# A change to a kernel

A Trainium2 kernel in raw Bass. Each change is traced through the code before it is run; then its result is given, and at the end why.

## The inputs

From the reference program:

~~~python
kernel_name = 'mk_hybrid_d1_jaxref_r8_5a811f'
~~~

The reference program's inputs, by name, type and shape:

~~~text
L0_attn_a_u: float32 [16, 256, 128]
L0_attn_a_w_in: float32 [128, 384]
L0_attn_a_b_in: float32 [384]
L0_attn_a_sf_w: float32 [384, 3]
L0_attn_a_sf_b: float32 [384]
L0_attn_a_f_w1: float32 [3, 64]
L0_attn_a_f_b1: float32 [64]
L0_attn_a_freq1: float32 [64]
L0_attn_a_f_w2: float32 [64, 64]
L0_attn_a_f_b2: float32 [64]
L0_attn_a_freq2: float32 [64]
L0_attn_a_f_w3: float32 [64, 64]
L0_attn_a_f_b3: float32 [64]
L0_attn_a_freq3: float32 [64]
L0_attn_a_f_wout: float32 [64, 128]
L0_attn_a_filt_bias: float32 [128]
L0_attn_a_w_out: float32 [128, 128]
L0_attn_a_b_out: float32 [128]
L0_attn_b_w_attn: float32 [128, 384]
L0_attn_b_w_proj: float32 [128, 128]
L0_ffn_gate_w: float32 [128, 8]
L0_ffn_sh_gate: float32 [128, 256]
L0_ffn_sh_up: float32 [128, 256]
L0_ffn_sh_down: float32 [256, 128]
L0_ffn_rt_gate: float32 [8, 128, 256]
L0_ffn_rt_up: float32 [8, 128, 256]
L0_ffn_rt_down: float32 [8, 256, 128]
~~~

## The kernel

This version passes the check below. Parts that the changes do not touch are left out, as marked.

~~~python
from contextlib import ExitStack
import numpy as np
import concourse.bass as bass
from concourse import mybir
F32 = mybir.dt.float32
BF16 = mybir.dt.bfloat16
I32 = mybir.dt.int32
U32 = mybir.dt.uint32
ALU = mybir.AluOpType
ACT = mybir.ActivationFunctionType
AX = mybir.AxisListType
P = 128
B, L, D = 16, 256, 128
TILES = B * L // P
PAIR = 4
PAIRS = TILES // PAIR
PT = PAIR * P
NF = 512
TAU = NF // P
SB = L // P
FB = NF // 2 // P
ORDER = 64
E = 8
# ... lines 24 to 26 left out
RING = 4
RT = -(-(TILES + E - 1) // RING) * RING
# ... lines 29 to 34 left out
ROUND = 1.5 * 2.0 ** 23
TWO_PI_HI = 6.28125
TWO_PI_LO = 2 * np.pi - TWO_PI_HI
PI_BELOW = 3.1415925
def packed(columns):
    at, where = 0, {}
# ... lines 41 to 51 left out
FILTER, FILTER_N = packed([("f_w2", ORDER), ("f_w3", ORDER), ("f_wout", D), ("f_vectors", 6)])
def shape_constants():
# ... lines 54 to 58 left out
    decay = np.exp(-t[:, None] * rates[None]) + 0.05
# ... lines 60 to 63 left out
    dft = np.stack([cos, sin], 1)
# ... lines 65 to 78 left out
def wait(eng, sem, value):
    if not isinstance(value, int) or value > 0:
        eng.wait_ge(sem, value)
def hybrid_block(nc, x, weights, filter_weights, f_w1, filt_bias, b_out, rt_gate, rt_up, rt_down,
                 tables, positions, out, phases=4):
    with ExitStack() as ctx:
# ... lines 85 to 88 left out
        bank = [ctx.enter_context(nc.psum_tensor(f"bank{i}", [P, 512], F32)) for i in range(8)]
# ... lines 90 to 102 left out
        decay = table("decay", "p (t d) -> p t d", t=TAU)
        dft = table("dft", "p (t c f) -> p t c f", t=TAU, c=2)
# ... lines 105 to 109 left out
        taps = weight("taps", "p (g k) -> p g k", g=3)
        b_in_sb, sf_b_sb = weight("b_in"), weight("sf_b")
        shared_gate, shared_up = weight("sh_gate"), weight("sh_up")
        shared_down = weight("sh_down", "p (i d) -> p i d", i=IB)
        f_w2_sb, f_w3_sb, f_wout_sb, f_vec = (filter_sb[:, a:b] for a, b in FILTER.values())
        positions_sb = sb("positions_sb", [3, NF])
        f_w1_sb = sb("f_w1_sb", [3, ORDER])
        filt_bias_row = sb("filt_bias_row", [1, D])
# ... lines 118 to 133 left out
        x_loaded = [sem(f"x_loaded{n}") for n in range(3)]
        filter_loaded = sem("filter_loaded")
        tables_loaded = [sem(f"tables_loaded{n}") for n in range(3)]
        weights_loaded = sem("weights_loaded")
# ... lines 138 to 141 left out
        class Norm:
            def __init__(self, name, n):
# ... lines 144 to 151 left out
                self.copied = sem(f"{name}_copied")
# ... lines 153 to 156 left out
        def norm_stats(dve, ln, k, added=None):
            n = ln.n
            if added is not None:
                dve.wait_ge(added, k + 1)
            wait(dve, ln.aggr, k)
            hold_vector(dve)
            for j in range(n):
                dve.bn_stats(stats[:, j, :], residual[:, bass.ds(k * n + j, 1), :]).then_inc(ln.bn, 1)
            dve.wait_ge(ln.bn, n * (k + 1))
            wait(dve, ln.normed, n * k)
            hold_vector(dve)
            for j in range(n):
                last = dve.bn_aggr(step_stats[:, j, :], stats[:, j, :])
            last.then_inc(ln.aggr, 1)
        def norm_rstd(pool, ln, k):
            n = ln.n
            pool.wait_ge(ln.aggr, k + 1)
            pool.tensor_tensor(step_rstd[:, 0:n], step_stats[:, 0:n, 1], eps_tile[:, 0:n], ALU.add).then_inc(ln.eps, 1)
            pool.wait_ge(ln.eps, k + 1)
            pool.tensor_tensor(step_rstd[:, 0:n], step_rstd[:, 0:n], neg_half[:, 0:n], ALU.pow).then_inc(ln.rstd, 1)
        def norm_apply(dve, ln, k):
            n = ln.n
            dve.wait_ge(ln.rstd, k + 1)
            wait(dve, ln.turned, k)
            for j in range(n):
                t = bass.ds(k * n + j, 1)
                dve.tensor_scalar(normed[:, j, :], residual[:, t, :], step_stats[:, j, 0:1], step_rstd[:, j:j + 1],
                                  ALU.subtract, ALU.mult).then_inc(ln.normed, 1)
        def keep_stats(dve, ln, tiles, k, added):
            at = k * tiles
# ... lines 187 to 189 left out
            for j in range(tiles):
                dve.bn_stats(stats[:, j, :], residual[:, bass.ds(at + j, 1), :]).then_inc(ln.bn, 1)
# ... lines 192 to 200 left out
        def norm_turn(pe, ln, k, into):
            n = ln.n
            pe.wait_ge(ln.normed, n * (k + 1))
            wait(pe, ln.copied, k)
# ... lines 205 to 207 left out
        ln_c = Norm("conv_ln", PAIR)
        spectrum = sb("spectrum", [P, 3, FB, D])
        filter_h = sb("filter_h", [ORDER, NF])
        filter_a = sb("filter_a", [ORDER, NF])
        filter_r = sb("filter_r", [ORDER, NF])
        filter_k = sb("filter_k", [P, TAU, D])
        conv_bias = sb("conv_bias", [P, 3])
        conv_edge = sb("conv_edge", [P, 3, 2])
        edge_tmp = sb("edge_tmp", [P, 3, 2])
# ... lines 217 to 222 left out
        flt = sem("flt")
        flt_pe = sem("flt_pe")
        flt_act = sem("flt_act")
        edges_made = sem("edges_made")
# ... lines 227 to 233 left out
        c_value_copied = sem("c_value_copied")
# ... lines 235 to 264 left out
        cmp_e = sb("cmp_e", [P, RT, E - 1])
        tile_expert_f = sb("tile_expert_f", [P, RT])
        tile_expert = sb("tile_expert", [P, RT], I32)
# ... lines 268 to 270 left out
        row_in = sb("row_in", [P, RING, D])
        row_in_t = sb("row_in_t", [P, RING, P])
        row_silu = sb("row_silu", [P, RING, I])
        row_act = sb("row_act", [P, RING, I])
        row_act_t = sb("row_act_t", [P, RING, IB, P])
        row_out = sb("row_out", [P, RING, D])
        normed_all = wide[:]
        class Experts:
            def __init__(self, name, stat_steps):
# ... lines 280 to 294 left out
                self.row_in = [s(f"row_in{r}") for r in range(RING)]
# ... lines 296 to 301 left out
                self.act_copied = s("act_copied")
                self.row_down = s("row_down")
                self.row_out = s("row_out")
                self.row_stored = [s(f"row_stored{r}") for r in range(RING)]
# ... lines 306 to 314 stand in the diff
            steps = n_items // ring
            last_whole = steps - 1 - -(-most // ring)
            def body(i, limit=None):
                for r in range(ring):
                    for lead, part in parts:
                        if limit is None or ring * i + r + lead < limit:
                            part(i + (r + lead) // ring, (r + lead) % ring)
            body(0)
            with eng.Fori(1, last_whole + 1) as i:
# ... lines 324 to 329 stand in the diff
        qk = silu_sh
        q_by_head = prod[:].rearrange("p (r a) (b t) -> p r (a b) t", r=2, b=2)
        v_aug = sb("v_aug", [P, 2, AT, HEADS, HC])
        scores_odd = sb("scores_odd", [P, AT * HEADS * P])
# ... lines 334 to 370 left out
        filter_loads = [(filter_sb[:], filter_weights), (positions_sb[:], positions), (f_w1_sb[:], f_w1),
                        (filt_bias_row[:], filt_bias.rearrange("(a d) -> a d", a=1))]
        table_parts = (0, TABLES["decay"][1], TABLES["inverse_dft"][1], TABLES_N)
# ... lines 374 to 377 left out
        def routed_io(sp, m):
            def load(i, r):
                wait(sp, m.row_turned, RING * i + r - RING + 1)
                sp.dma_start(row_in[:, r, :], sorted_rows[bass.ds((RING * i + r) * P, P), :]
                             ).then_inc(m.row_in[r], 16)
            sp.wait_ge(m.sent, 16 * TILES)
# ... lines 384 to 389 stand in the diff
            a, b = table_parts[1:3]
            sp.dma_start(tables_sb[:, a:b], tables[:, a:b]).then_inc(tables_loaded[1], 16)
            for dst, src in expert_loads:
                sp.dma_start(dst, src).then_inc(loaded_experts, 16)
            sp.wait_ge(const_made, 7)
            sp.dma_start(sorted_rows.rearrange("(t p) d -> p t d", p=P),
                         zeros[:, 0:D].unsqueeze(1).to_broadcast([P, RT, D])).then_inc(zero_rows_stored, 16)
            if phases >= 2:
                routed_io(sp, moe[0])
            if phases >= 4:
                routed_io(sp, moe[1])
            if phases in (1, 3):
                sp.wait_ge(c_added if phases == 1 else a_added, PAIRS if phases == 1 else B)
            for k in range(PAIRS):
                if phases in (2, 4):
                    sp.wait_ge(moe[phases // 2 - 1].summed, k + 1)
                sp.dma_start(out_v[:, k * PAIR:(k + 1) * PAIR, :], residual[:, k * PAIR:(k + 1) * PAIR, :]
                             ).then_inc(stored, 16)
            sp.wait_ge(stored, 16 * PAIRS)
            sp.wait_ge(zero_rows_stored, 16)
            sp.wait_ge(loaded_experts, 16 * len(expert_loads))
            sp.wait_ge(tables_loaded[2], 16)
# ... lines 412 to 417 left out
        def fetch_rows(pool, m):
            for r in range(RING):
                pool.wait_ge(m.row_stored[r], 16 * (RT // RING))
# ... lines 421 to 424 left out
        def experts_pool(pool, m):
            pool.wait_ge(m.ln.kept, m.stat_steps)
            pool.tensor_tensor(rstd[:], mean_var[:, :, 1], eps_tile[:], ALU.add).then_inc(m.ln.eps, 1)
# ... lines 428 to 432 left out
        def _(pool):
# ... lines 434 to 437 left out
            pool.memset(v_aug[:], 0.0).then_inc(const_made, 1)
            pool.memset(state[:], 0.0).then_inc(const_made, 1)
            pool.memset(eps_tile[:], LN_EPS).then_inc(const_made, 1)
            pool.wait_ge(const_made, 7)
# ... lines 442 to 447 stand in the diff
                pool.tensor_tensor(spect_y[:, 0, :], prod[:, 0, :], prod[:, 1, :], ALU.subtract).then_inc(c_spect, 1)
                pool.wait_ge(c_prod, 4 * k + 4)
                pool.tensor_tensor(spect_y[:, 1, :], prod[:, 2, :], prod[:, 3, :], ALU.add).then_inc(c_spect, 1)
            def out_bias(k):
                pool.wait_ge(ln_c.normed, PAIR * (k + 1))
                here = residual[:, bass.ds(k * PAIR, PAIR), :]
# ... lines 454 to 469 stand in the diff
            if phases < 3:
                return
            def clear_future(t):
                def part(i, r):
                    b = 2 * i + r
                    for n in range(2):
                        pool.wait_ge(a_copied, 4 * b + 2 * t + n + 1)
                        wait(pool, a_cleared, 4 * b + 2 * t + n - 3)
                        hold_gpsimd(pool, 2 * t + n)
                        s = scores[r][:, t, (2 * n + 1) * GROUPS:(2 * n + 2) * GROUPS, :]
                        pool.affine_select(out=s, in_=s, compare_op=ALU.is_ge, fill=0.0, base=0,
                                           pattern=[[0, GROUPS], [1, P]], channel_multiplier=-1).then_inc(a_cleared, 1)
                return part
            pipelined(pool, [(4, lambda i, r: norm_rstd(pool, ln_a, 2 * i + r)), (2, clear_future(0)),
# ... lines 484 to 487 left out
        def mm(pe, out_, lhsT, rhs, start=True, stop=True, **kw):
            return pe.matmul(out_, lhsT, rhs, start=start, stop=stop, **kw)
        def experts_pe(pe, m):
            def turn(i, r):
                k = 2 * i + r
                pe.wait_ge(m.ln.normed, PAIR * (k + 1))
                wait(pe, m.ln.copied, k - 1)
# ... lines 495 to 497 left out
            def gate(i, r):
                k = 2 * i + r
                pe.wait_ge(m.ln.copied, k + 1)
                for j in range(PAIR):
                    last = mm(pe, bank[1][:, bass.ds((k * PAIR + j) * E, E)], normed_t[:, j * P:(j + 1) * P],
                              gate_sb)
                last.then_inc(m.logits, 1)
            pipelined(pe, [(1, turn), (0, gate)], PAIRS, 2)
            pe.wait_ge(m.route, 7)
            all_chosen = chosen_b[:].rearrange("p t e -> p (t e)")
            mm(pe, bank[2][:, 0:TILES * E], before_b[:], all_chosen)
            mm(pe, bank[3][:, 0:TILES * E], ones_b[:], all_chosen).then_inc(m.counted, 1)
            def up(i, r):
                k = 2 * i + r
                pe.wait_ge(m.kept, k + 1)
                for b in range(IB):
                    wait(pe, m.act, IB * (k - 1) + b + 1)
                    mm(pe, bank[4 + b][:], shared_gate[:, b * P:(b + 1) * P], normed_all[:, bass.ds(k * PT, PT)])
                    mm(pe, bank[6 + b][:], shared_up[:, b * P:(b + 1) * P], normed_all[:, bass.ds(k * PT, PT)]
                       ).then_inc(m.up, 1)
            def down(i, r):
# ... lines 519 to 521 left out
                for j in range(PAIR):
                    for b in range(IB):
                        last = mm(pe, bank[1][:, j * P:(j + 1) * P], act_sh[:, r, b, j * P:(j + 1) * P],
# ... lines 525 to 527 left out
            pipelined(pe, [(1, up), (0, down)], PAIRS, 2)
# ... lines 529 to 531 left out
            def expert_of(i, r):
                return pe.value_load(tile_expert[0:1, bass.ds(RING * i + r, 1)], min_val=0, max_val=E - 1)
            def expert_columns(e, at, n):
                return experts[:, bass.ds(e * WE + at, n)]
# ... lines 536 to 538 left out
            def row_up(i, r):
                e = up_expert[0]
                pe.wait_ge(m.row_copied, RING * i + r + 1)
                mm(pe, bank[2 + r][:], row_in_t[:, r, :], expert_columns(e, 0, 2 * I)).then_inc(m.row_up, 1)
            def act_turn(i, r):
                pe.wait_ge(m.row_act, RING * i + r + 1)
# ... lines 545 to 547 left out
            def row_down(i, r):
                e = expert_of(i, r)
                pe.wait_ge(m.act_copied, RING * i + r + 1)
                wait(pe, m.row_out, RING * i + r)
                for b in range(IB):
                    last = mm(pe, bank[7][:, 0:D], row_act_t[:, r, b, :], expert_columns(e, 2 * I + b * D, D),
                              start=(b == 0), stop=(b == IB - 1))
                last.then_inc(m.row_down, 1)
            pe.wait_ge(m.route, 8)
            pe.wait_ge(m.added, PAIRS)
# ... lines 558 to 592 stand in the diff
            def forward(k):
                pe.wait_ge(c_value_copied, k + 1)
                wait(pe, c_prod, 4 * k)
                v = value_t[:].rearrange("p (b s) d -> p s b d", s=SB)
                for c in range(2):
                    for f in range(FB):
                        o = bank[4 + c][:, f * 2 * D:(f + 1) * 2 * D].rearrange("p (b d) -> p b d", b=2)
                        for s in range(SB):
                            last = mm(pe, o, dft[:, s, c, f * P:(f + 1) * P], v[:, s, :, :],
                                      start=(s == 0), stop=(s == SB - 1))
                    last.then_inc(c_forward, 1)
            def inverse(k):
                pe.wait_ge(c_spect, 2 * k + 2)
                wait(pe, c_gated, k)
                y = spect_y[:].rearrange("p c (f b d) -> p c f b d", f=FB, b=2)
                for b in range(2):
                    for c in range(2):
                        for f in range(FB):
                            last = mm(pe, bank[6][:, b * L:(b + 1) * L], y[:, c, f, b, :], inverse_dft[:, c, f, :],
                                      start=(c == 0 and f == 0), stop=(c == 1 and f == FB - 1))
                last.then_inc(c_inverse, 1)
            def project_out(k):
                pe.wait_ge(c_gated, k + 1)
                wait(pe, c_added, k)
                for j in range(PAIR):
                    last = mm(pe, bank[7][:, j * P:(j + 1) * P], gated[:, j * P:(j + 1) * P], w_out_sb)
                last.then_inc(c_out, 1)
# ... lines 620 to 645 stand in the diff
            pe.wait_ge(const_made, 9)
            pe.wait_ge(tables_loaded[2], 16)
            experts_pe(pe, moe[0])
            if phases < 3:
# ... lines 650 to 653 left out
            def att_project(i, r):
                b = 2 * i + r
                pe.wait_ge(ln_a.copied, b + 1)
                wait(pe, a_relu, b)
                mm(pe, bank[1][:, 0:L], w_attn_sb[:, 0:D], normed_t[:, 0:L])
                mm(pe, bank[1][:, L:2 * L], w_attn_sb[:, D:2 * D], normed_t[:, 0:L]).then_inc(a_proj, 1)
                for t in range(AT):
                    last = mm(pe, bank[0][:, t * D:(t + 1) * D], normed_t[:, t * P:(t + 1) * P],
# ... lines 662 to 668 left out
            def att_scores(t):
                def part(i, r):
                    b = 2 * i + r
                    pe.wait_ge(a_by_head, b + 1)
                    for g in range(GROUPS):
                        wait(pe, a_copied if g % 2 else a_masked, 4 * b + 2 * t + g // 2)
                        rows_g = slice(32 * g, 32 * g + 32)
                        mm(pe, bank[4 + g % 2][:].rearrange("p (h q) -> p h q", h=GROUPS),
                           qk[rows_g, r, L + t * P:L + (t + 1) * P], q_by_head[rows_g, r, :, t * P:(t + 1) * P]
                           ).then_inc(a_score, 1)
                return part
            def att_state(i, r):
# ... lines 681 to 683 left out
                mm(pe, bank[3][:, 2 * P:2 * P + HEADS * HV].rearrange("p (h e) -> p h e", e=HV), k_tok[:],
# ... lines 685 to 702 left out
            def att_y_back(t):
                def part(i, r):
                    b = 2 * i + r
                    pe.wait_ge(a_y_rows, b + 1)
                    wait(pe, a_y, 2 * b + t)
                    for g in range(GROUPS):
                        last = pe.transpose(bank[2][:, g * P:(g + 1) * P], y_rows[:, t, g, :], ident)
                    last.then_inc(a_y_back, 1)
# ... lines 711 to 734 left out
        def experts_act(act, m):
            def keep(i, r):
# ... lines 737 to 740 left out
                copy(act, normed_t[:], bank[2 * r][:]).then_inc(m.ln.copied, 1)
            pipelined(act, [(0, keep)], PAIRS, 2)
# ... lines 743 to 746 left out
            with act.Fori(0, PAIRS) as k:
# ... lines 748 to 751 left out
            def row_copy(i, r):
                act.wait_ge(m.row_turned, RING * i + r + 1)
                wait(act, m.row_up, RING * i + r - RING + 1)
                copy(act, row_in_t[:, r, :], bank[0][:, 0:P]).then_inc(m.row_copied, 1)
            def row_silu_(i, r):
                act.wait_ge(m.row_up, RING * i + r + 1)
                wait(act, m.row_act, RING * i + r - RING + 1)
                act.activation(row_silu[:, r, :], bank[2 + r][:, 0:I], ACT.Silu).then_inc(m.row_silu, 1)
            def act_copy(i, r):
                act.wait_ge(m.act_turned, RING * i + r + 1)
                wait(act, m.row_down, RING * i + r - RING + 1)
                copy(act, row_act_t[:, r, :, :].rearrange("p b t -> p (b t)"), bank[6][:, 0:I]
                     ).then_inc(m.act_copied, 1)
            def row_store(i, r):
                act.wait_ge(m.row_out, RING * i + r + 1)
                act.dma_start(sorted_out[bass.ds((RING * i + r) * P, P), :], row_out[:, r, :]
                              ).then_inc(m.row_stored[r], 16)
# ... lines 769 to 775 stand in the diff
            act.dma_start(b_out_all[:], b_out.rearrange("(a d) -> a d", a=1).to_broadcast([P, D])
# ... lines 777 to 785 stand in the diff
                copy(act, normed_t[:], bank[0][:]).then_inc(ln_c.copied, 1)
            def copy_value(k):
                act.wait_ge(c_value_turned, k + 1)
                wait(act, c_forward, 2 * k)
                copy(act, value_t[:].rearrange("p j d -> p (j d)"), bank[0][:]).then_inc(c_value_copied, 1)
            def tap2(k):
                act.wait_ge(c_proj, k + 1)
                for g in range(3):
                    if g:
                        wait(act, c_value, k)
                        dst = conv_xv[:, g - 1, :]
                    else:
# ... lines 798 to 811 stand in the diff
            if phases < 3:
                return
            def att_normed(i, r):
                b = 2 * i + r
                act.wait_ge(ln_a.turned, b + 1)
                wait(act, a_vproj, b)
                copy(act, normed_t[:, 0:L], bank[0][:, 0:L]).then_inc(ln_a.copied, 1)
# ... lines 819 to 845 left out
            def att_scores_copy(t):
                def part(i, r):
                    b = 2 * i + r
                    for n in range(2):
                        g = 2 * n + 1
                        act.wait_ge(a_score, AT * GROUPS * b + t * GROUPS + g + 1)
                        wait(act, a_y_mm, b - 1)
                        copy(act, scores[r][:, t, g * GROUPS:(g + 1) * GROUPS, :].rearrange("p h q -> p (h q)"),
                             bank[5][:]).then_inc(a_copied, 1)
# ... lines 855 to 872 left out
        def experts_dve(dve, m):
            dve.wait_ge(m.ln.rstd, 1)
            def apply_kept(i, r):
                k = 2 * i + r
                wait(dve, m.ln.turned, k - 1)
                for j in range(PAIR):
                    t = bass.ds(k * PAIR + j, 1)
                    dve.tensor_scalar(normed_of[r][:, j, :], residual[:, t, :], mean_var[:, t, 0], rstd[:, t],
                                      ALU.subtract, ALU.mult).then_inc(m.ln.normed, 1)
# ... lines 882 to 888 left out
            def then(ins):
                step[0] += 1
                ins.then_inc(m.route, 1)
# ... lines 892 to 901 left out
        def route_rest(dve, m, step, then, bc):
            dve.wait_ge(m.counted, 1)
            tmp = sem_steps
            def t2(ins):
                tmp[1] += 1
                ins.then_inc(tmp[0], 1)
# ... lines 908 to 930 left out
            t2(dve.tensor_tensor(best[:], rstd[:], score[:], ALU.mult))
            if m is moe[0]:
                dve.wait_ge(zero_rows_stored, 16)
        def experts_main(dve, m):
            def gate_up(i, r):
                k = 2 * i + r
                for b in range(IB):
                    dve.wait_ge(m.silu, IB * k + b + 1)
                    wait(dve, m.down, k - 1)
                    dve.tensor_tensor(act_sh[:, r, b, :], silu_sh[:, b, :], bank[6 + b][:], ALU.mult
                                      ).then_inc(m.act, 1)
            def add_shared(i, r):
# ... lines 943 to 945 left out
                dve.tensor_tensor(here, here, bank[1][:].rearrange("p (j d) -> p j d", j=PAIR), ALU.add
                                  ).then_inc(m.added, 1)
            def scale_rows(i, r):
                k = 2 * i + r
                for j in range(PAIR):
                    t = bass.ds(k * PAIR + j, 1)
                    dve.tensor_scalar(rows[:, t, :], residual[:, t, :], mean_var[:, t, 0], best[:, t],
                                      ALU.subtract, ALU.mult).then_inc(m.rows, 1)
# ... lines 954 to 956 left out
            pipelined(dve, [(3, scale_rows), (1, gate_up), (0, add_shared_after)], PAIRS, 2)
            def row_gate_up(i, r):
                dve.wait_ge(m.row_silu, RING * i + r + 1)
                wait(dve, m.act_turned, RING * i + r - RING + 1)
                dve.tensor_tensor(row_act[:, r, :], row_silu[:, r, :], bank[2 + r][:, I:2 * I], ALU.mult).then_inc(m.row_act, 1)
            def row_result(i, r):
                dve.wait_ge(m.row_down, RING * i + r + 1)
                wait(dve, m.row_stored[r], 16 * i)
                dve.tensor_copy(row_out[:, r, :], bank[7][:, 0:D]).then_inc(m.row_out, 1)
            pipelined(dve, [(2, row_gate_up), (0, row_result)])
        def add_routed(dve, m, k, n):
            dve.wait_ge(m.back, 16 * TILES)
            here, got = (a[:, bass.ds(k * n, n), :] for a in (residual, rows))
            dve.tensor_tensor(here, here, got, ALU.add).then_inc(m.summed, 1)
# ... lines 971 to 1024 stand in the diff
                for g in range(3):
                    dve.wait_ge(c_tap2, 3 * k + g + 1)
                    dst = seqs(conv_xv[:, g - 1, :] if g else gates[:, bass.ds(k * PT, PT)])
                    src = seqs(bank[1 + g][:])
                    dve.tensor_tensor(dst[:, :, 0:2], dst[:, :, 0:2],
                                      conv_edge[:, g, :].unsqueeze(1).to_broadcast([P, 2, 2]), ALU.add
                                      ).then_inc(c_edge, 1)
                    dve.wait_ge(c_edge, 3 * k + g + 1)
                    dve.scalar_tensor_tensor(dst[:, :, 1:L], src[:, :, 0:L - 1], taps[:, g, 1:2], dst[:, :, 1:L],
                                             ALU.mult, ALU.add).then_inc(c_tap1, 1)
                    dve.wait_ge(c_tap1, 3 * k + g + 1)
                    dve.scalar_tensor_tensor(dst[:, :, 2:L], src[:, :, 0:L - 2], taps[:, g, 0:1], dst[:, :, 2:L],
                                             ALU.mult, ALU.add).then_inc(c_conv, 1)
                dve.wait_ge(c_conv, 3 * k + 3)
                wait(dve, c_value_turned, k)
                dve.tensor_tensor(value_c[:], conv_xv[:, 0, :], conv_xv[:, 1, :], ALU.mult).then_inc(c_value, 1)
            def products(k):
                wait(dve, c_spect, 2 * k)
                for n, (c, part) in enumerate(((0, 0), (1, 1), (1, 2), (0, 1))):
                    dve.wait_ge(c_forward, 2 * k + c + 1)
                    dve.tensor_tensor(
                        prod[:, n, :].rearrange("p (f b d) -> p f b d", f=FB, b=2),
                        bank[4 + c][:].rearrange("p (f b d) -> p f b d", f=FB, b=2),
                        spectrum[:, part, :, :].unsqueeze(2).to_broadcast([P, FB, 2, D]), ALU.mult).then_inc(c_prod, 1)
            def gate(k):
                dve.wait_ge(c_inverse, k + 1)
                wait(dve, c_out, k)
                dve.tensor_tensor(gated[:], bank[6][:], gates[:, bass.ds(k * PT, PT)], ALU.mult).then_inc(c_gated, 1)
            def add_conv(k):
                dve.wait_ge(c_out, k + 1)
                dve.wait_ge(c_bias, k + 1)
                here = residual[:, bass.ds(k * PAIR, PAIR), :]
                dve.tensor_tensor(here, here, bank[7][:].rearrange("p (j d) -> p j d", j=PAIR), ALU.add
# ... lines 1058 to 1090 stand in the diff
            dve.wait_ge(tables_loaded[2], 16)
            dve.wait_ge(const_made, 9)
            def experts_vector(m):
                route_rest(dve, m, *experts_dve(dve, m))
# ... lines 1095 to 1097 left out
            if phases < 3:
                with dve.Fori(0, PAIRS) as k:
                    add_routed(dve, moe[0], k, PAIR)
                return
            def att_in(i, r):
                b = 2 * i + r
                add_routed(dve, moe[0], b, AT)
                norm_stats(dve, ln_a, b, moe[0].summed)
            def att_feature_sum(i, r):
# ... lines 1107 to 1109 left out
                dve.scalar_tensor_tensor(qk[:, r, :], att_exp, 1.0, att_relu, ALU.min, ALU.add).then_inc(a_qk, 1)
            def att_mask(t):
                def part(i, r):
                    b = 2 * i + r
                    for n in range(2):
                        g = 2 * n
                        dve.wait_ge(a_score, AT * GROUPS * b + t * GROUPS + g + 1)
                        wait(dve, a_y_mm, b - 1)
                        dve.tensor_tensor(scores[r][:, t, g * GROUPS:(g + 1) * GROUPS, :],
                                          bank[4][:].rearrange("p (h q) -> p h q", h=GROUPS),
                                          causal.unsqueeze(1).to_broadcast([P, GROUPS, P]), ALU.mult
                                          ).then_inc(a_masked, 1)
                return part
            def att_state(i, r):
# ... lines 1124 to 1126 left out
                dve.tensor_tensor(state[:, r, :, 0:HV],
                                  bank[3][:, 2 * P:2 * P + HEADS * HV].rearrange("p (h e) -> p h e", e=HV),
                                  own_head.rearrange("p (h e) -> p h e", e=HV), ALU.mult).then_inc(a_state, 1)
            def att_divide(t):
                def part(i, r):
                    b = 2 * i + r
                    dve.wait_ge(a_y_back, 2 * b + t + 1)
                    y = bank[2][:].rearrange("p (h e) -> p h e", e=HC)
                    here = den[:, t * HEADS:(t + 1) * HEADS]
                    wait(dve, a_y, 2 * b + t - 1)
                    dve.tensor_scalar(here, y[:, :, HD], ATT_EPS, None, ALU.add).then_inc(a_den, 1)
                    dve.wait_ge(a_den, 4 * b + 2 * t + 1)
                    dve.reciprocal(here, here).then_inc(a_den, 1)
                    dve.wait_ge(a_den, 4 * b + 2 * t + 2)
                    wait(dve, a_y_turned, b)
                    dve.tensor_tensor(att_y[:, t, :].rearrange("p (h e) -> p h e", e=HD), y[:, :, 0:HD],
                                      here.unsqueeze(2).to_broadcast([P, HEADS, HD]), ALU.mult).then_inc(a_y, 1)
# ... lines 1144 to 1160 left out
FLT_LAYER = 6
FLT_K = 3 * FLT_LAYER + 2
FLT_SPECTRUM = FLT_K + 5
# ... lines 1164 to 1196 left out
~~~

## The check

Each version is built for the chip and then run in the instruction-level simulator with its race detector on. The run must end, and the outputs must be finite and agree with the reference within bounds. A version can fail by a data race, a semaphore race, a deadlock, NaN or inf, wrong values, a read of memory that it has not written, or a refusal by the build. The simulator fills memory that was never written with NaN and refuses most reads of bytes that still belong to an earlier tile. The race detector takes semaphore waits and drains, with what follows from them, as order. Queue order serves between TensorE's matmuls and transposes, except in the row-tile case below; on another engine it does not order a compute instruction's write after an earlier compute instruction's read, whatever the distance. It also counts as data races, when nothing orders them, two engines on one PSUM bank and 32-partition quadrant, reads included; two matmuls from different row tiles of one tiling mode into one bank and quadrant; and two Pool instructions in which different Q7 cores both read or both write the same 16 partitions, the cores being counted from each operand's start partition. A wait on an engine's compute instruction covers its earlier compute instructions. Most reads of SBUF or PSUM bytes last written under another tensor's name are refused, padding included.

## Change 1, to the kernel above

~~~diff
--- before.py
+++ after.py
@@ -306,9 +306,11 @@
                 self.back = s("back")
                 self.summed = s("summed")
         moe = [Experts("moe0", PAIRS), Experts("moe1", B)]
-        def pipelined(eng, parts, n_items=RT, ring=RING):
+        def pipelined(eng, parts, n_items=RT, ring=RING, before=None):
             most = max(lead for lead, _ in parts)
             for n in range(-most, 0):
+                if before and n in before:
+                    before[n]()
                 for lead, part in parts:
                     if n + lead >= 0:
                         part((n + lead) // ring, (n + lead) % ring)
@@ -324,6 +326,8 @@
                 body(i)
             for i in range(last_whole + 1, steps):
                 body(i, n_items)
+        def each(part):
+            return lambda i, r: part(i)
         AT = 2
         ln_a = Norm("att_ln", AT)
         att_exp, att_relu = conv_xv[:, 0, :], conv_xv[:, 1, :]
@@ -384,6 +388,7 @@
             pipelined(sp, [(0, load)])
         @block.sync
         def _(sp):
+            sp.dma_start(*filter_loads[0]).then_inc(filter_loaded, 16)
             for n in range(3):
                 a, b = x_parts[n:n + 2]
                 sp.dma_start(residual[:, a:b, :], x_v[:, a:b, :]).then_inc(x_loaded[n], 16)
@@ -442,6 +447,8 @@
             pool.memset(v_aug[:].rearrange("p r t h e -> p (r t h) e")[:, :, HD:HV], 1.0).then_inc(const_made, 1)
             pool.affine_select(out=before_b[:], in_=ones_b[:], compare_op=ALU.is_gt, fill=0.0, base=0,
                                pattern=[[1, P]], channel_multiplier=-1).then_inc(const_made, 1)
+            def norm_rstd_c(k):
+                norm_rstd(pool, ln_c, k)
             def spectrum_sums(k):
                 wait(pool, c_inverse, k)
                 pool.wait_ge(c_prod, 4 * k + 2)
@@ -454,16 +461,7 @@
                 pool.tensor_tensor(here, here, b_out_all[:].rearrange("p (a d) -> p a d", a=1).to_broadcast(
                     [P, PAIR, D]), ALU.add).then_inc(c_bias, 1)
             pool.wait_ge(weights_loaded, 32)
-            norm_rstd(pool, ln_c, 0)
-            norm_rstd(pool, ln_c, 1)
-            out_bias(0)
-            with pool.Fori(0, PAIRS - 2) as k:
-                spectrum_sums(k)
-                norm_rstd(pool, ln_c, k + 2)
-                out_bias(k + 1)
-            spectrum_sums(PAIRS - 2)
-            out_bias(PAIRS - 1)
-            spectrum_sums(PAIRS - 1)
+            pipelined(pool, [(3, each(norm_rstd_c)), (2, each(out_bias)), (1, each(spectrum_sums))], PAIRS, 1)
             if phases < 2:
                 return
             experts_pool(pool, moe[0])
@@ -558,35 +556,37 @@
             pipelined(pe, [(2, load_expert), (0, act_turn), (2, row_up), (3, row_turn), (0, row_down)])
         @block.tensor
         def _(pe):
-            pe.wait_ge(filter_loaded, 16 * len(filter_loads))
-            mm(pe, bank[0][0:ORDER, :], f_w1_sb[:], positions_sb[:]).then_inc(flt_pe, 1)
-            for n, w in enumerate((f_w2_sb, f_w3_sb)):
-                pe.wait_ge(flt_act, n + 1)
-                mm(pe, bank[0][0:ORDER, :], w, filter_h[:]).then_inc(flt_pe, 1)
-            pe.wait_ge(flt_act, 3)
-            for t in range(TAU):
-                last = mm(pe, bank[1][:, t * D:(t + 1) * D], filter_h[:, t * P:(t + 1) * P], f_wout_sb)
-            last.then_inc(flt_pe, 1)
-            pe.wait_ge(flt, FLT_K)
-            pe.wait_ge(tables_loaded[0], 16)
-            pe.wait_ge(tables_loaded[1], 16)
-            pe.wait_ge(weights_loaded, 32)
-            for c in range(2):
-                for f in range(FB):
-                    at = (c * FB + f) * D
-                    for t in range(TAU):
-                        last = mm(pe, bank[2][:, at:at + D], dft[:, t, c, f * P:(f + 1) * P], filter_k[:, t, :],
-                                  start=(t == 0), stop=(t == TAU - 1))
-            last.then_inc(flt_pe, 1)
+            def filter_network():
+                pe.wait_ge(filter_loaded, 16 * len(filter_loads))
+                mm(pe, bank[4][0:ORDER, :], f_w1_sb[:], positions_sb[:]).then_inc(flt_pe, 1)
+                for n, w in enumerate((f_w2_sb, f_w3_sb)):
+                    pe.wait_ge(flt_act, n + 1)
+                    mm(pe, bank[4][0:ORDER, :], w, filter_h[:]).then_inc(flt_pe, 1)
+                pe.wait_ge(flt_act, 3)
+                for t in range(TAU):
+                    last = mm(pe, bank[5][:, t * D:(t + 1) * D], filter_h[:, t * P:(t + 1) * P], f_wout_sb)
+                last.then_inc(flt_pe, 1)
+            def filter_spectrum():
+                pe.wait_ge(flt, FLT_K)
+                pe.wait_ge(tables_loaded[1], 16)
+                for c in range(2):
+                    for f in range(FB):
+                        at = (c * FB + f) * D
+                        for t in range(TAU):
+                            last = mm(pe, bank[6][:, at:at + D], dft[:, t, c, f * P:(f + 1) * P], filter_k[:, t, :],
+                                      start=(t == 0), stop=(t == TAU - 1))
+                last.then_inc(flt_pe, 1)
             def project(k):
                 pe.wait_ge(ln_c.copied, k + 1)
+                if isinstance(k, int) and k == 0:
+                    pe.wait_ge(weights_loaded, 32)
                 wait(pe, c_conv, 3 * k)
                 for g in range(3):
                     last = mm(pe, bank[1 + g][:], w_in_sb[:, g * D:(g + 1) * D], normed_t[:])
                 last.then_inc(c_proj, 1)
             def turn_value(k):
                 pe.wait_ge(c_value, k + 1)
-                pe.wait_ge(ln_c.copied, k + 1)
+                pe.wait_ge(ln_c.copied, min(k + 3, PAIRS) if isinstance(k, int) else k + 3)
                 for j in range(PAIR):
                     last = pe.transpose(bank[0][:, j * P:(j + 1) * P], value_c[:, j * P:(j + 1) * P], ident)
                 last.then_inc(c_value_turned, 1)
@@ -620,26 +620,14 @@
             def conv_turn(k):
                 wait(pe, c_value_copied, k)
                 norm_turn(pe, ln_c, k, bank[0])
-            pe.wait_ge(flt, FLT_SPECTRUM)
-            conv_turn(0)
-            project(0)
-            turn_value(0)
-            conv_turn(1)
-            forward(0)
-            project(1)
-            inverse(0)
-            with pe.Fori(1, PAIRS - 1) as k:
-                turn_value(k)
-                conv_turn(k + 1)
-                forward(k)
-                project_out(k - 1)
-                project(k + 1)
-                inverse(k)
-            turn_value(PAIRS - 1)
-            forward(PAIRS - 1)
-            project_out(PAIRS - 2)
-            inverse(PAIRS - 1)
-            project_out(PAIRS - 1)
+            def first_turn():
+                pe.wait_ge(tables_loaded[0], 16)
+            def spectrum_first():
+                filter_spectrum()
+                pe.wait_ge(flt, FLT_SPECTRUM)
+            pipelined(pe, [(1, each(turn_value)), (2, each(project)), (0, each(inverse)), (1, each(forward)),
+                           (0, each(project_out)), (3, each(conv_turn))], PAIRS, 1,
+                      {-3: first_turn, -2: filter_network, -1: spectrum_first})
             if phases < 2:
                 return
             pe.wait_ge(loaded_experts, 16 * len(expert_loads))
@@ -769,7 +757,7 @@
             pipelined(act, [(1, act_copy), (3, row_silu_), (4, row_copy), (0, row_store)])
         @block.scalar
         def _(act):
-            for dst, src in filter_loads:
+            for dst, src in filter_loads[1:]:
                 act.dma_start(dst, src).then_inc(filter_loaded, 16)
             act.dma_start(tables_sb[:, 0:table_parts[1]], tables[:, 0:table_parts[1]]).then_inc(tables_loaded[0], 16)
             act.dma_start(weights_sb[:], weights).then_inc(weights_loaded, 16)
@@ -777,9 +765,11 @@
                           ).then_inc(weights_loaded, 16)
             a, b = table_parts[2:4]
             act.dma_start(tables_sb[:, a:b], tables[:, a:b]).then_inc(tables_loaded[2], 16)
-            for n in range(3):
-                act.wait_ge(flt, FLT_LAYER * (n + 1))
-                act.activation(filter_h[:], filter_r[:], ACT.Sin).then_inc(flt_act, 1)
+            def filter_sines():
+                for n in range(3):
+                    act.wait_ge(flt, FLT_LAYER * (n + 1))
+                    act.activation(filter_h[:], filter_r[:], ACT.Sin).then_inc(flt_act, 1)
+                act.wait_ge(edges_made, 4)
             def copy_normed(k):
                 act.wait_ge(ln_c.turned, k + 1)
                 wait(act, c_proj, k)
@@ -798,14 +788,8 @@
                         dst = gates[:, bass.ds(k * PT, PT)]
                     act.activation(dst, bank[1 + g][:], ACT.Identity, bias=conv_bias[:, g:g + 1],
                                    scale=taps[:, g, 2:3]).then_inc(c_tap2, 1)
-            act.wait_ge(edges_made, 4)
-            copy_normed(0)
-            tap2(0)
-            with act.Fori(0, PAIRS - 1) as k:
-                copy_value(k)
-                copy_normed(k + 1)
-                tap2(k + 1)
-            copy_value(PAIRS - 1)
+            pipelined(act, [(1, each(copy_value)), (2, each(tap2)), (3, each(copy_normed))], PAIRS, 1,
+                      {-2: filter_sines})
             if phases < 2:
                 return
             experts_act(act, moe[0])
@@ -971,54 +955,51 @@
         sem_steps = [sem("router_steps"), 0]
         @block.vector
         def _(dve):
-            dve.wait_ge(x_loaded[0], 16)
-            norm_stats(dve, ln_c, 0)
-            norm_apply(dve, ln_c, 0)
-            dve.wait_ge(x_loaded[1], 16)
-            norm_stats(dve, ln_c, 1)
-            dve.wait_ge(weights_loaded, 32)
-            es = [0]
-            def edge_step(ins):
-                es[0] += 1
-                ins.then_inc(edges_made, 1)
-                dve.wait_ge(edges_made, es[0])
-            edge_step(dve.tensor_tensor(conv_edge[:, :, 0], taps[:, :, 0], taps[:, :, 1], ALU.add))
-            edge_step(dve.tensor_tensor(conv_bias[:], conv_edge[:, :, 0], taps[:, :, 2], ALU.add))
-            edge_step(dve.tensor_tensor(conv_bias[:], conv_bias[:], b_in_sb, ALU.mult))
-            edge_step(dve.tensor_tensor(conv_bias[:], conv_bias[:], sf_b_sb, ALU.add))
-            edge_step(dve.tensor_copy(conv_edge[:, :, 1], taps[:, :, 0]))
-            edge_step(dve.tensor_tensor(edge_tmp[:], conv_edge[:], b_in_sb.unsqueeze(2).to_broadcast([P, 3, 2]),
-                                        ALU.mult))
-            edge_step(dve.tensor_scalar(conv_edge[:], edge_tmp[:], -1.0, None, ALU.mult))
             fs = [0]
             def flt_step(ins):
                 fs[0] += 1
                 ins.then_inc(flt, 1)
                 dve.wait_ge(flt, fs[0])
-            for n in range(3):
-                dve.wait_ge(flt_pe, n + 1)
-                flt_step(dve.tensor_scalar(filter_a[:], bank[0][0:ORDER, :], f_vec[:, 2 * n:2 * n + 1],
-                                           f_vec[:, 2 * n + 1:2 * n + 2], ALU.add, ALU.mult))
-                flt_step(dve.tensor_scalar(filter_r[:], filter_a[:], float(1 / (2 * np.pi)), ROUND, ALU.mult, ALU.add))
-                flt_step(dve.tensor_scalar(filter_r[:], filter_r[:], ROUND, None, ALU.subtract))
-                flt_step(dve.scalar_tensor_tensor(filter_a[:], filter_r[:], -TWO_PI_HI, filter_a[:], ALU.mult, ALU.add))
-                flt_step(dve.scalar_tensor_tensor(filter_a[:], filter_r[:], -float(TWO_PI_LO), filter_a[:],
-                                                  ALU.mult, ALU.add))
-                flt_step(dve.tensor_scalar(filter_r[:], filter_a[:], PI_BELOW, -PI_BELOW, ALU.min, ALU.max))
-                assert fs[0] == FLT_LAYER * (n + 1)
-            dve.wait_ge(flt_pe, 4)
-            dve.wait_ge(tables_loaded[0], 16)
-            flt_step(dve.tensor_tensor(filter_k[:], bank[1][:].rearrange("p (t d) -> p t d", t=TAU), decay, ALU.mult))
-            flt_step(dve.tensor_tensor(filter_k[0:1, 0, :], filter_k[0:1, 0, :], filt_bias_row[:], ALU.add))
-            assert fs[0] == FLT_K
-            dve.wait_ge(flt_pe, 5)
-            half = FB * D
-            for part, src in ((0, 0), (1, 1), (2, 0)):
-                flt_step(dve.tensor_copy(spectrum[:, part, :, :].rearrange("p f d -> p (f d)"),
-                                         bank[2][:, src * half:(src + 1) * half]))
-            flt_step(dve.tensor_copy(spectrum[0:1, 2, 0, :], bank[2][0:1, half:half + D]))
-            flt_step(dve.memset(spectrum[0:1, 1, 0, :], 0.0))
-            assert fs[0] == FLT_SPECTRUM
+            def filter_layers():
+                for n in range(3):
+                    dve.wait_ge(flt_pe, n + 1)
+                    flt_step(dve.tensor_scalar(filter_a[:], bank[4][0:ORDER, :], f_vec[:, 2 * n:2 * n + 1],
+                                               f_vec[:, 2 * n + 1:2 * n + 2], ALU.add, ALU.mult))
+                    flt_step(dve.tensor_scalar(filter_r[:], filter_a[:], float(1 / (2 * np.pi)), ROUND, ALU.mult, ALU.add))
+                    flt_step(dve.tensor_scalar(filter_r[:], filter_r[:], ROUND, None, ALU.subtract))
+                    flt_step(dve.scalar_tensor_tensor(filter_a[:], filter_r[:], -TWO_PI_HI, filter_a[:], ALU.mult, ALU.add))
+                    flt_step(dve.scalar_tensor_tensor(filter_a[:], filter_r[:], -float(TWO_PI_LO), filter_a[:],
+                                                      ALU.mult, ALU.add))
+                    flt_step(dve.tensor_scalar(filter_r[:], filter_a[:], PI_BELOW, -PI_BELOW, ALU.min, ALU.max))
+                    assert fs[0] == FLT_LAYER * (n + 1)
+                dve.wait_ge(weights_loaded, 32)
+                es = [0]
+                def edge_step(ins):
+                    es[0] += 1
+                    ins.then_inc(edges_made, 1)
+                    dve.wait_ge(edges_made, es[0])
+                edge_step(dve.tensor_tensor(conv_edge[:, :, 0], taps[:, :, 0], taps[:, :, 1], ALU.add))
+                edge_step(dve.tensor_tensor(conv_bias[:], conv_edge[:, :, 0], taps[:, :, 2], ALU.add))
+                edge_step(dve.tensor_tensor(conv_bias[:], conv_bias[:], b_in_sb, ALU.mult))
+                edge_step(dve.tensor_tensor(conv_bias[:], conv_bias[:], sf_b_sb, ALU.add))
+                edge_step(dve.tensor_copy(conv_edge[:, :, 1], taps[:, :, 0]))
+                edge_step(dve.tensor_tensor(edge_tmp[:], conv_edge[:], b_in_sb.unsqueeze(2).to_broadcast([P, 3, 2]),
+                                            ALU.mult))
+                edge_step(dve.tensor_scalar(conv_edge[:], edge_tmp[:], -1.0, None, ALU.mult))
+            def filter_to_spectrum():
+                dve.wait_ge(flt_pe, 4)
+                dve.wait_ge(tables_loaded[0], 16)
+                flt_step(dve.tensor_tensor(filter_k[:], bank[5][:].rearrange("p (t d) -> p t d", t=TAU), decay, ALU.mult))
+                flt_step(dve.tensor_tensor(filter_k[0:1, 0, :], filter_k[0:1, 0, :], filt_bias_row[:], ALU.add))
+                assert fs[0] == FLT_K
+                dve.wait_ge(flt_pe, 5)
+                half = FB * D
+                for part, src in ((0, 0), (1, 1), (2, 0)):
+                    flt_step(dve.tensor_copy(spectrum[:, part, :, :].rearrange("p f d -> p (f d)"),
+                                             bank[6][:, src * half:(src + 1) * half]))
+                flt_step(dve.tensor_copy(spectrum[0:1, 2, 0, :], bank[6][0:1, half:half + D]))
+                flt_step(dve.memset(spectrum[0:1, 1, 0, :], 0.0))
+                assert fs[0] == FLT_SPECTRUM
             def short_conv(k):
                 def seqs(ap):
                     return ap.rearrange("p (b t) -> p b t", b=2)
@@ -1058,33 +1039,15 @@
                                   ).then_inc(c_added, 1)
             def conv_stats(k):
                 keep_stats(dve, moe[0].ln, PAIR, k, c_added)
-            short_conv(0)
-            norm_apply(dve, ln_c, 1)
-            products(0)
-            short_conv(1)
-            gate(0)
-            dve.wait_ge(x_loaded[2], 16)
-            norm_stats(dve, ln_c, 2)
-            with dve.Fori(1, PAIRS - 2) as k:
-                norm_apply(dve, ln_c, k + 1)
-                products(k)
-                add_conv(k - 1)
-                conv_stats(k - 1)
-                short_conv(k + 1)
-                gate(k)
-                norm_stats(dve, ln_c, k + 2)
-            norm_apply(dve, ln_c, PAIRS - 1)
-            products(PAIRS - 2)
-            add_conv(PAIRS - 3)
-            conv_stats(PAIRS - 3)
-            short_conv(PAIRS - 1)
-            gate(PAIRS - 2)
-            products(PAIRS - 1)
-            add_conv(PAIRS - 2)
-            gate(PAIRS - 1)
-            conv_stats(PAIRS - 2)
-            add_conv(PAIRS - 1)
-            conv_stats(PAIRS - 1)
+            def conv_stats_in(k):
+                if isinstance(k, int):
+                    dve.wait_ge(x_loaded[min(k, 2)], 16)
+                norm_stats(dve, ln_c, k)
+            def conv_apply(k):
+                norm_apply(dve, ln_c, k)
+            pipelined(dve, [(3, each(conv_stats_in)), (3, each(conv_apply)), (2, each(short_conv)), (0, each(gate)),
+                            (1, each(products)), (0, each(add_conv)), (0, each(conv_stats))], PAIRS, 1,
+                      {-2: filter_layers, -1: filter_to_spectrum})
             if phases < 2:
                 return
             dve.wait_ge(c_added, PAIRS)
~~~

### Trace

1. The diff, in order.
 - `pipelined` gains `before`, a dict of callables run in prologue trips; `each` adapts a one-argument part.
 - SP now issues `filter_loads[0]` (`filter_sb`), incrementing `filter_loaded`; ACT keeps `filter_loads[1:]`.
 - Pool: `norm_rstd_c`, `out_bias`, `spectrum_sums` go through `pipelined` with leads 3, 2, 1.
 - PE: the filter network moves from banks 0, 1, 2 to 4, 5, 6; `project` gains a weights wait; `turn_value` waits on a larger `ln_c.copied`; the loop becomes `pipelined`.
 - ACT: the sines become a `before` entry at -2; loop with leads 1, 2, 3.
 - DVE: filter and edge work becomes `before` entries at -2 and -1; `conv_stats_in` carries the `x_loaded` waits; loop with leads up to 3.

2. `pipelined` with `n_items=PAIRS`, `ring=1`. B*L/P is 32 tiles, so `PAIRS` is 8. `most` is 3, so the prologue runs n = -3, -2, -1; each trip runs `before[n]()` and then, in list order, each part with `n + lead >= 0`. `steps` is 8 and `last_whole` is 8 - 1 - 3 = 4. `body(0)`, then `Fori(1, 5)`, then bodies 5 to 7 with the limit 8. The largest index in the loop is 4 + 3 = 7, and trip 7 runs only lead 0. The indices stay inside 0..7.

3. `filter_loaded`: one DMA on SP and three on ACT, 16 each, total 64. PE waits for `16 * len(filter_loads)` = 64, the full sum. The Trainium skill says intermediate values do not tell which bytes landed; no intermediate value is waited on in the printed lines. Closed.

4. DVE start. n = -3: `conv_stats_in(0)` waits `x_loaded[0]`, `norm_stats(0)`; `norm_apply(0)` waits `ln.rstd` >= 1 and raises `normed` to 4. Pool at n = -3 runs `norm_rstd(0)`, which waits `aggr` >= 1. Is `step_rstd` overwritten while `norm_apply(0)` reads it? `norm_rstd(1)` waits `aggr` >= 2, and `norm_stats(1)` reaches its `bn_aggr` only after `wait(dve, ln.normed, 4)`. Closed by that wait. In the Fori (k = 4 to 7) `conv_stats_in` has no `x_loaded` wait, but k = 2 and 3 already waited `x_loaded[2]`, the last part.

5. Filter exchange at n = -2. PE `filter_network` writes bank 4 and raises `flt_pe`; DVE `filter_layers` reads bank 4 and raises `flt` to 6, 12, 18; ACT `filter_sines` waits those values and raises `flt_act`. PE reaches `filter_network` after `conv_turn(0)`, DVE after `norm_apply(0)`, ACT after `copy_normed(0)`, which needs `turned` >= 1 from `conv_turn(0)`. `conv_turn(0)` needs `normed` >= 4, which step 4 gives. Each layer overwrites bank 4 only after `flt_act`, which follows the DVE reads of it. The exchange completes. The edge steps then wait `weights_loaded` 32, and ACT goes on at `edges_made` >= 4.

6. Bank 0 at the new leads. Four parts touch it: `conv_turn` and `turn_value` write it on PE, `copy_normed` and `copy_value` read it on ACT. The PE list is `turn_value` (1), `project` (2), `inverse` (0), `forward` (1), `project_out` (0), `conv_turn` (3). By hand:
 - n = -3: `first_turn`, `conv_turn(0)`.
 - n = -2: `filter_network`, `project(0)`, `conv_turn(1)`.
 - n = -1: `spectrum_first`, `turn_value(0)`, `project(1)`, `forward(0)`, `conv_turn(2)`.
 - n = 0: `turn_value(1)`, `project(2)`, `inverse(0)`, `forward(1)`, `project_out(0)`, `conv_turn(3)`.
 Before the change the order was `conv_turn(0)`, `project(0)`, `turn_value(0)`, `conv_turn(1)`: one value turn lay between two norm turns.

7. Question: does `conv_turn(1)`, now ahead of `turn_value(0)`, wait for something that comes after it? The unchanged lines are `def conv_turn(k):` and `wait(pe, c_value_copied, k)`. With k = 0 the helper emits nothing. With k = 1 the value is an int above zero, so PE waits `c_value_copied` >= 1. The printed increment is in `copy_value`: `copy(act, value_t...).then_inc(c_value_copied, 1)`, preceded by `act.wait_ge(c_value_turned, k + 1)`. For k = 0 that is `c_value_turned` >= 1, raised by `last.then_inc(c_value_turned, 1)` in `turn_value(0)`.

 `turn_value(0)` stands in PE's stream at n = -1, after the wait of `conv_turn(1)` at n = -2. PE blocks on a count that only its own later instruction can start. On ACT `copy_value(0)` is at n = -1 behind `copy_normed(1)`, which itself needs `turned` >= 2 from `conv_turn(1)`. The cycle is closed twice over. The Trainium skill's architecture page gives each engine its own instruction stream, synchronised only by semaphores, so nothing lets PE jump past the wait.

8. Question: could the counter have another source before then? The name `c_value_copied` appears in its declaration, in `copy_value`, in `forward` (a wait of k + 1) and in `conv_turn`. The parts list on ACT runs `copy_value` only through lead 1, so its first call is at n = -1. No printed line raises it sooner.

9. The new wait in `turn_value`: `pe.wait_ge(ln_c.copied, min(k + 3, PAIRS) ...)`. For k = 0 it asks for `copied` >= 3, which needs `copy_normed(2)` and so `conv_turn(2)`. At n = -1 `conv_turn(2)` is last in the list, after `turn_value(0)`; only `conv_turn(0)` and `conv_turn(1)` precede it, so `copied` could be at most 2 there. In a middle trip, n = 2, `turn_value(3)` asks for 6, while norm turns 0 to 4 precede it and give 5. This is a second self-wait, met later than the one in step 7.

10. What the other engines do meanwhile. DVE at n = -2 runs `norm_stats(1)`, `norm_apply(1)` (needs `turned` >= 1, present) and `short_conv(0)`, which needs `tap2(0)`, which needs `c_proj` >= 1 from `project(0)`. `project(0)` precedes `conv_turn(1)`, waits `copied` >= 1 and `weights_loaded`, and is met. So `value_c` is made and `c_value` becomes 1, with nobody to turn it. DVE then stops in `filter_to_spectrum` or just after: `flt_pe` reaches 4, `filter_k` is formed, and `flt_pe` >= 5 needs `filter_spectrum` on PE at n = -1. It halts there.

11. Races before the halt. `project(0)` writes banks 1 to 3, the filter uses 4 and 5, `conv_turn` uses 0, and none overlaps. The `f_wout` matmul into bank 5 is read by DVE only after `flt_pe` >= 4. `out_bias(0)` on Pool adds into `residual` after `normed` >= 4, which covers `norm_apply(0)`'s reads and, earlier on the same DVE queue, the `bn_stats` reads. No race shows in this stretch. The new operands are legal for their engines: PE writes and VectorE reads PSUM, and Pool touches only SBUF.

12. Weighing. The wait in `conv_turn(1)` is certain on every schedule and comes before the wait in `turn_value(0)`. Nothing printed fails ahead of it. The forecast is that PE stops in the second prologue trip, ACT, DVE, Pool and SP then wait on it, and the run ends in a deadlock.

Verdict before the run: it deadlocks (chance of passing: 2 in 100).

### Result

The version deadlocked.

~~~text
DeadlockException: Deadlock detected!
simulate(): machine quiescent with 18 timeline(s) still parked — deadlock:
  core 0 I-223: parked on SemWait { wait: SyncWait { sync_type: semaphore, id: 113, ant_name: Some("conv_ln_aggr"), wait_mode: sem_ge_imm, wait_value: Some(3), wait_reg: None }, receive_overhead_ns: 35 }
  core 0 I-3977: parked on SemWait { wait: SyncWait { sync_type: semaphore, id: 118, ant_name: Some("conv_ln_turned"), wait_mode: sem_ge_imm, wait_value: Some(2), wait_reg: None }, receive_overhead_ns: 4 }
  core 0 I-5013: parked on SemWait { wait: SyncWait { sync_type: semaphore, id: 121, ant_name: Some("flt_pe"), wait_mode: sem_ge_imm, wait_value: Some(5), wait_reg: None }, receive_overhead_ns: 7 }
[cut]
~~~

## Trying a fix

Step 7 found the block in `conv_turn(1)` and step 9 the one in `turn_value`; `conv_ln_turned` >= 2, `flt_pe` >= 5 and `conv_ln_aggr` >= 3 are ACT, DVE and Pool behind it. Each wait must count only the bank 0 copies whose turns precede it: `k - 1` and `k + 2`.

~~~diff
--- before.py
+++ after.py
@@ -587,5 +587,5 @@
             def turn_value(k):
                 pe.wait_ge(c_value, k + 1)
-                pe.wait_ge(ln_c.copied, min(k + 3, PAIRS) if isinstance(k, int) else k + 3)
+                pe.wait_ge(ln_c.copied, min(k + 2, PAIRS) if isinstance(k, int) else k + 2)
                 for j in range(PAIR):
                     last = pe.transpose(bank[0][:, j * P:(j + 1) * P], value_c[:, j * P:(j + 1) * P], ident)
@@ -619,5 +619,5 @@
                 last.then_inc(c_out, 1)
             def conv_turn(k):
-                wait(pe, c_value_copied, k)
+                wait(pe, c_value_copied, k - 1)
                 norm_turn(pe, ln_c, k, bank[0])
             def first_turn():
~~~

`turn_value(k)` follows `conv_turn(k + 1)` and `conv_turn(k)` follows `turn_value(k - 2)`, so both waits can be met and still cover the last reader of bank 0. At the tail, `forward(6)` covers `copy_value(6)` before `turn_value(7)`. The main risk is the shared `stats` tile: `conv_stats` now runs directly before the next `norm_stats`, whose order likely rests on a wait in `keep_stats`, not printed. The run should pass. Chance of passing: 76 in 100.

The patched version passed the check.

The passing run confirms the two edits together; the patched version was not run on a chip. The patch cures the fault and gives up nothing: leads, list order and overlap stay, and no order is added beyond what bank 0 needs. The `k + 2` hunk was not run alone, though the code requires it. The forecast's remark on `keep_stats` guesses at left-out lines, and the run showed no race on `stats`.

## Why change 1 failed

The deciding rule, from the code and the Trainium skill's architecture page: an engine runs its own stream, so a wait needs a count reachable without its later instructions. Before the change, `turn_value(k)` stood ahead of `conv_turn(k + 1)`, which protected the unchanged wait. A chip would hang too (not run).

The trace in hindsight. The forecast of a deadlock was right, and step 7 decided it. The message bears out step 10's halt of DVE and step 7's blocked ACT. PE's own wait is not in the printed part of the message; that it is the one in `conv_turn(1)` follows from these two waits and the code. Step 9's second self-wait was never reached in the failing run; it follows from the code alone, and the patched version does not have it, since `k + 2` asks for 2 at `turn_value(0)` and 5 at `turn_value(3)`, which the norm turns ahead of them supply.

To carry over. When a hand-ordered loop is rewritten as a software pipeline with new leads, recompute each semaphore wait's count from the new order. Check in the prologue, the loop and the tail that no engine waits on a count that depends on its own later instruction, and that the last reader of the shared buffer is still covered.
